# A change to a kernel

A Trainium2 kernel in raw Bass. Each change is traced through the code before it is run; then its result is given, and at the end why.

## The inputs

From the reference program:

~~~python
kernel_name = 'mk_adj_preln_d2_adj_r2_6a01e2'
_drawn_inputs = setup_inputs
def setup_inputs(seed: int=0):
    np.random.seed(seed)
    _w = jnp.asarray
    def _rec_inputs():
        import jax
        import jax.numpy as jnp
        _gk = jax.random.key(seed)
        x = -0.0005207 + 1.001 * jax.random.normal(jax.random.fold_in(_gk, 1), (8192, 128), jnp.float32)
        _a = jax.random.bernoulli(jax.random.fold_in(_gk, 2), 0.000488281, (8192, 8192))
        _a = jnp.logical_or(_a, jnp.swapaxes(_a, -1, -2))
        _a = jnp.logical_or(_a, jnp.eye(8192, dtype=bool))
        adj = _a.astype(jnp.int32)
        return (x, adj)
    x, adj = _rec_inputs()
    def _L0_gnn_setup():
        import jax, jax.numpy as jnp
        import numpy as np
        ALPHA = 0.2
        NEG_INF = -9000000000000000.0
        key = jax.random.key(seed)
        k1, k2, k3, k4 = jax.random.split(key, 4)
        N, F_in, F_out = (4096, 128, 128)
        x = jax.random.normal(k1, (N, F_in), dtype=jnp.float32)
        adj = jax.random.randint(k2, (N, N), 0, 2, dtype=jnp.int32)
        W = jax.random.normal(k3, (F_in, F_out), dtype=jnp.float32) * (1.0 / np.sqrt(F_in))
        a = jax.random.normal(k4, (2 * F_out, 1), dtype=jnp.float32) * 0.05
        return {'x': x, 'adj': adj, 'W': W, 'a': a}
    _L0_gnn_all = _L0_gnn_setup()
    _L0_gnn_in = {k: v for k, v in _L0_gnn_all.items() if k in ('W', 'a')}
    del _L0_gnn_all
    def _L1_gnn_setup():
        import math
        import jax, jax.numpy as jnp
        import numpy as np
        N = 4096
        F_IN = 128
        F_OUT = 128
        key = jax.random.key(seed)
        ks = jax.random.split(key, 9)
        s = 1.0 / math.sqrt(F_IN)
        return {'x': jax.random.normal(ks[0], (N, F_IN), dtype=jnp.float32), 'adj': jax.random.randint(ks[1], (N, N), 0, 2, dtype=jnp.int32), 'Wq': jax.random.uniform(ks[2], (F_OUT, F_IN), jnp.float32, -s, s), 'bq': jax.random.uniform(ks[3], (F_OUT,), jnp.float32, -s, s), 'Wk': jax.random.uniform(ks[4], (F_OUT, F_IN), jnp.float32, -s, s), 'bk': jax.random.uniform(ks[5], (F_OUT,), jnp.float32, -s, s), 'Wv': jax.random.uniform(ks[6], (F_OUT, F_IN), jnp.float32, -s, s), 'bv': jax.random.uniform(ks[7], (F_OUT,), jnp.float32, -s, s)}
    _L1_gnn_all = _L1_gnn_setup()
    _L1_gnn_in = {k: v for k, v in _L1_gnn_all.items() if k in ('Wq', 'bq', 'Wk', 'bk', 'Wv', 'bv')}
    del _L1_gnn_all
    return {'x': x, 'adj': adj, 'L0_gnn_W': _L0_gnn_in['W'], 'L0_gnn_a': _L0_gnn_in['a'], 'L1_gnn_Wq': _L1_gnn_in['Wq'], 'L1_gnn_bq': _L1_gnn_in['bq'], 'L1_gnn_Wk': _L1_gnn_in['Wk'], 'L1_gnn_bk': _L1_gnn_in['bk'], 'L1_gnn_Wv': _L1_gnn_in['Wv'], 'L1_gnn_bv': _L1_gnn_in['bv']}
def setup_inputs(seed=0):
    import zlib
    import numpy as np
    out = dict(_drawn_inputs(seed))
    spreads = {}
    factors = {'L1_gnn_Wq': 4.857, 'L1_gnn_bq': 8.0, 'L1_gnn_Wk': 4.468, 'L1_gnn_bk': 8.0}
    for name, (base, spread) in spreads.items():
        noise = np.random.default_rng([zlib.crc32(name.encode()), seed]).standard_normal(out[name].shape)
        drawn = base * np.exp(spread * noise) if base else spread * noise
        out[name] = jnp.asarray(drawn.astype(out[name].dtype))
    for name, factor in factors.items():
        out[name] = (out[name] * factor).astype(out[name].dtype)
    return out
~~~

## The kernel

This version passes the check below. Parts that the changes do not touch are left out, as marked.

~~~python
from contextlib import ExitStack
import concourse.bass as bass
from concourse import mybir
P = 128
F32 = mybir.dt.float32
F16 = mybir.dt.float16
BF16 = mybir.dt.bfloat16
I32 = mybir.dt.int32
U32 = mybir.dt.uint32
U16 = mybir.dt.uint16
ALU = mybir.AluOpType
ACT = mybir.ActivationFunctionType
# ... lines 13 to 20 left out
DEPTH = 3
ROUND = 1.5 * 2 ** 29
SLOTS = 24
REGULAR = 6
OVER = SLOTS - REGULAR
OWN = 1 + REGULAR
CHUNKS = 3
ROWS = OWN + CHUNKS
QCOLS = CHUNKS * 128
GROUP = 4
QUARTERS = 4
# ... lines 32 to 37 stand in the diff
    T = N // P
    G = T // GROUP
    SCALE = float(D) ** -0.5
    DE = D + 1
    QUARTER = N // QUARTERS
    x_tiles = x.rearrange("(t p) d -> p t d", p=P)
    out_tiles = out.rearrange("(t p) d -> p t d", p=P)
    col = lambda v: v.rearrange("(p o) -> p o", o=1)
    table0 = nc.dram_tensor("table0", [N + 1, WIDTH], F32, kind="Internal").ap()
    table1 = nc.dram_tensor("table1", [N + 1, D], F32, kind="Internal").ap()
    with ExitStack() as ctx:
        ARENA = 53000
        arena = ctx.enter_context(nc.sbuf_tensor("arena", [P, ARENA], F32))
# ... lines 51 to 53 left out
        def place(shape, dt=F32):
            count = 1
            for n in shape:
                count *= n
            words = -(-count * (2 if dt in (BF16, F16, U16) else 4) // 4)
# ... lines 59 to 64 left out
            v = v[:, 0:count]
# ... lines 66 to 70 left out
        X = place([T, D])
# ... lines 72 to 95 left out
        slot_all = place([T, CHUNKS])
        pad_all = place([T, 1 + SLOTS], BF16)
        iota_q = place([CHUNKS])
        iota_over = place([OVER])
        iota_odd = place([QCOLS], F16)
        mine = place([GROUP, QCOLS])
        dist = place([2, QCOLS], F16)
        hot = place([GROUP, CHUNKS, OVER])
        owned_list = place([GROUP, CHUNKS, DEALT])
# ... lines 105 to 108 left out
        weighted = place([CHUNKS, P])
# ... lines 110 to 113 left out
        slot_e = place([2, CHUNKS, OVER])
        S = place([2, 1 + SLOTS])
        neg_max = place([2, 1])
        gap = place([2, CHUNKS])
# ... lines 118 to 145 left out
        upto = place([P], BF16)
# ... lines 147 to 160 left out
        over16 = place([2], BF16)
        dealt = place([GROUP, DEALT])
        e10 = place([ROWS])
        picked = place([CHUNKS, OVER])
        ww = place([D + 2])
        stage = place([GROUP, D])
# ... lines 167 to 202 left out
        wrsum = place([1])
        wrrec = place([1])
        wAT = place([P])
        wz = place([D])
        wzneg = place([D])
        wzexp = place([D])
        wzpos = place([D])
        bank = lambda n: psum[:, n, :]
        V = [bank(0), bank(1)]
        deal_ps = [bank(2 + k)[:, 0:CHUNKS * DEALT].rearrange("p (c k) -> p c k", c=CHUNKS) for k in range(2)]
# ... lines 213 to 219 stand in the diff
        own_ps = [bank(k)[:, 0:CHUNKS * P].rearrange("p (c q) -> p c q", c=CHUNKS) for k in range(2)]
        uq_ps = [bank(2 + k)[:, 0:CHUNKS * DE].rearrange("p (c d) -> p c d", c=CHUNKS) for k in range(2)]
        h_col_ps = bank(7)[:, 0:P]
        u_ps = bank(7)[:, 128:128 + DE]
        accT_ps = [bank(4 + k)[:, 256:256 + P] for k in range(2)]
        o_ps = [bank(4 + k)[:, 384:384 + D] for k in range(2)]
        consts_in = sem("consts_in")
        x_in = [sem(f"x_in{k}") for k in range(4)]
        diag_in = sem("diag_in")
        pool_consts = sem("pool_consts")
# ... lines 230 to 251 left out
        top_done = sem("top_done")
        decoded = sem("decoded")
# ... lines 254 to 256 left out
        count_done = sem("count_done")
        count_kept = sem("count_kept")
        ends_done = sem("ends_done")
        split_done = sem("split_done")
        in_step = sem("in_step")
        mine_done = sem("mine_done")
        deal_done = sem("deal_done")
# ... lines 264 to 266 left out
        owned_done = sem("owned_done")
# ... lines 268 to 296 left out
        shift_done = sem("shift_done")
        stage_done = sem("stage_done")
        table1_in = sem("table1_in")
# ... lines 300 to 344 left out
        w_o_done = sem("w_o_done")
        w_z_done = sem("w_z_done")
        w_zneg_done = sem("w_zneg_done")
        w_zpos_done = sem("w_zpos_done")
        w_zexp_done = sem("w_zexp_done")
        w_y_done = sem("w_y_done")
        w_x_done = sem("w_x_done")
        WCH = 512
        WCHUNKS = N // WCH
        PER_QUARTER = max(QUARTER // WCH, 1)
        WTILES = WCH // P
# ... lines 356 to 363 stand in the diff
            return not isinstance(t, int) or 0 <= t - lag < T
        def at_least(eng, what, n):
            if not isinstance(n, int) or n > 0:
                eng.wait_ge(what, n)
        def unrolled(body, end):
            for g in range(end):
                body(g)
        def bodies(eng, body, lo, hi, end):
            for g in range(lo):
                body(g)
            with eng.Fori(lo, hi) as g:
# ... lines 375 to 381 left out
        def groups(eng, body):
            body(0, True, G == 1)
            with eng.Fori(1, G - 1) as g:
                body(g, False, False)
            body(G - 1, False, True)
        one = lambda v: v.rearrange("p (o k) -> p o k", o=1)
        @block.sync
        def _(sp):
            for k in range(4):
                sp.dma_start(X[:, 16 * k:16 * k + 16, :], x_tiles[:, 16 * k:16 * k + 16, :]).then_inc(x_in[k], 16)
            def load_adj(tile, k, q):
                sp.dma_start(adj_sb[:, k, q, :], adj[bass.ds(tile * P, P), q * QUARTER:(q + 1) * QUARTER])\
                  .then_inc(adj_in[k][q], 16)
            for n, w in enumerate((W, Wq, Wk, Wv)):
                sp.dma_start(weights[:, n, :], w).then_inc(consts_in, 16)
            for n, v in enumerate((a[0:D, :], a[D:2 * D, :], col(bq), col(bk))):
                sp.dma_start(cols[:, n:n + 1], v).then_inc(consts_in, 16)
            sp.dma_start(bvrow[0:1, :], bv.rearrange("(o d) -> o d", o=1)).then_inc(consts_in, 16)
            for n in range(2):
                for q in range(QUARTERS):
                    load_adj(n, n, q)
            def load_group(g):
                for b in range(GROUP):
                    s = g * GROUP + b
                    if live(s, -2):
# ... lines 407 to 413 stand in the diff
            bodies(sp, load_group, 4, 15, 19)
            sp.wait_ge(flag_done, 1)
            whole = sp.value_load(flag[0:1, 0:1], min_val=0, max_val=1)
            with sp.If(whole > 0):
                sp.wait_ge(x_done, T)
                sp.wait_ge(stage_done, T)
                sp.wait_ge(table1_in, 16 * G)
                sp.dma_start(X[:, :, :], x_tiles).then_inc(w_x_again, 16)
                for layer in range(2):
                    def load_whole(t, first):
                        for q in range(QUARTERS):
# ... lines 425 to 428 left out
                            sp.dma_start(wadj[:, q, :], adj[bass.ds(t * P, P), q * QUARTER:(q + 1) * QUARTER])\
# ... lines 430 to 432 left out
                sp.dma_start(out_tiles, X[:, :, :]).then_inc(out_written, 16)
                sp.wait_ge(out_written, 16)
            with sp.Else():
                sp.wait_ge(table1_in, 16 * G)
                def write_out(g):
                    sp.wait_ge(x_done, T + (g + 1) * GROUP)
                    sp.dma_start(out_tiles[:, bass.ds(g * GROUP, GROUP), :], X[:, bass.ds(g * GROUP, GROUP), :])\
                      .then_inc(out_written, 16)
                def own_rows(g):
                    for b in range(GROUP):
                        t = g * GROUP + b
                        sp.wait_ge(summed, T + t - 3)
                        sp.dma_start(Gt[:, b, 0, 0:D], table1[bass.ds(t * P + 1, P), :]).then_inc(self_in[b], 16)
                    if not isinstance(g, int) or g >= 2:
                        write_out(g - 2)
                bodies(sp, own_rows, 2, G, G)
                write_out(G - 2)
                write_out(G - 1)
                sp.wait_ge(out_written, 16 * G)
        @block.gpsimd
        def _(pool):
            small = dict(channel_multiplier=0, allow_small_or_imprecise_dtypes=True)
            scratch_u, scratch_p, scratch_q = hT[:, 0, 0:P], h_rows.rearrange("p a b d -> p (a b d)"), mine[:, 0, :]
# ... lines 456 to 472 left out
            nc.gpsimd.iota(iota_q[:, :], pattern=[[P, CHUNKS]], base=0, channel_multiplier=1,
# ... lines 474 to 484 left out
            for v in range(T):
# ... lines 486 to 488 left out
                for c in range(ROWS - 1):
                    pool.indirect_dma_start(Gt[:, v % GROUP, c + 1, :], None, table0,
                                            bass.IndirectOffsetOnAxis(idx_all[:, v, c:c + 1], 0))\
# ... lines 492 to 494 left out
            with pool.If(whole > 0):
                for layer in range(2):
                    with pool.Fori(0, WCHUNKS) as i:
                        pool.wait_ge(w_h_done, (i + 1) * WTILES + layer * T)
                        nc.gpsimd.tensor_copy(wH[:, bass.ds(i * WTILES, WTILES), :], wstage[:, :, :]).then_inc(w_h_kept, 1)
                    pool.wait_ge(w_ht_done, (layer + 1) * WCHUNKS)
                    def copy_rows(i, first):
                        if layer or not first:
                            pool.wait_ge(w_u_done, i + layer * T)
                        nc.gpsimd.tensor_copy(wrows[:, :], wHT[:, bass.ds(i * P, P)]).then_inc(w_rows_done, 1)
                    counted(pool, T, copy_rows)
            with pool.Else():
# ... lines 507 to 509 left out
                pool.wait_ge(table1_in, 16 * G)
                for t in range(T):
                    pool.wait_ge(summed, T + t - 3)
                    for c in range(ROWS - 1):
                        pool.indirect_dma_start(Gt[:, t % GROUP, c + 1, 0:D], None, table1,
                                                bass.IndirectOffsetOnAxis(idx_all[:, t, c:c + 1], 0))\
                            .then_inc(rows_in[t % GROUP], 16)
        @block.vector
        def _(dve):
# ... lines 519 to 525 left out
            nc.vector.tensor_copy(upto[:, :], hT[:, 0, 0:P]).then_inc(dve_consts, 1)
            nc.vector.tensor_scalar(iota_odd[:, :], mine[:, 0, :], 2.0, 1.0, ALU.mult, ALU.add).then_inc(dve_consts, 1)
# ... lines 528 to 531 left out
            for k in range(GROUP):
                nc.vector.tensor_copy(dealt[:, k, 0:P], ident[:, :]).then_inc(dve_consts, 1)
# ... lines 534 to 541 left out
            def hide_diag(tile, k):
                nc.vector.tensor_scalar(off_diag[:, k, :], ident16[:, :], neg_diag[:, bass.ds(tile, 1)], None, ALU.mult)\
# ... lines 544 to 561 left out
            for k in range(4):
                dve.wait_ge(x_in[k], 16)
                for n in range(16 * k, 16 * k + 16):
                    nc.vector.bn_stats(stats0[:, n, :], X[:, n, :]).then_inc(stats0_done, 1)
# ... lines 566 to 590 left out
            def keep_rows(i):
# ... lines 592 to 594 left out
                at_least(dve, table0_in[i % 4], 16 * (i // 4))
# ... lines 596 to 603 left out
            def decode(pair, k, tile):
                step = [0]
                def done(ins):
                    ins.then_inc(decoded, 1)
                    step[0] += 1
                def after(n):
                    dve.wait_ge(decoded, DECODE * pair + n)
                flat = words[:, k, :, :].rearrange("p n w -> p (n w)")
                high = lambda v: v.bitcast(U16).rearrange("p (n w h) -> p n w h", n=2, h=2)[:, :, :, 1]
                dve.wait_ge(top_done, tile + 2)
                done(nc.vector.tensor_scalar(moved[:, :], flat, ROUND, None, ALU.add))
                after(1)
                done(nc.vector.tensor_scalar(rounded[:, :], moved[:, :], -ROUND, None, ALU.add))
                after(2)
                done(nc.vector.tensor_single_scalar(tops[:, 0, :].bitcast(I32), rounded.bitcast(I32), 0x7F800000,
                                                    ALU.bitwise_and))
                done(nc.vector.tensor_tensor(node_base[:, :], flat, rounded[:, :], ALU.subtract))
                after(3)
                done(nc.vector.tensor_tensor(bits[:, 0, :], rounded[:, :], tops[:, 0, :], ALU.subtract))
                after(4)
                done(nc.vector.tensor_tensor(node_base.rearrange("p (n w) -> p n w", n=2), node_base.rearrange("p (n w) -> p n w", n=2),
                                             one(part_c).to_broadcast([P, 2, WORDS]), ALU.add))
                after(5)
                done(nc.vector.tensor_single_scalar(tops[:, 1, :].bitcast(I32), bits[:, 0, :].bitcast(I32), 0x7F800000,
                                                    ALU.bitwise_and))
                after(6)
                done(nc.vector.scalar_tensor_tensor(out=cand[:, :, 0:WORDS], in0=high(tops[:, 0, :]), scalar=4.0,
                                                    in1=node_base.rearrange("p (n w) -> p n w", n=2), op0=ALU.mult, op1=ALU.add))
                after(7)
                done(nc.vector.tensor_tensor(bits[:, 1, :], bits[:, 0, :], tops[:, 1, :], ALU.subtract))
                after(9)
                done(nc.vector.tensor_single_scalar(tops[:, 2, :].bitcast(I32), bits[:, 1, :].bitcast(I32), 0x7F800000,
                                                    ALU.bitwise_and))
                after(10)
                done(nc.vector.scalar_tensor_tensor(
                    out=second.rearrange("p n a w -> p n (a w)"),
                    in0=tops[:, 1:DEPTH, :].rearrange("p n w -> p (n w)").bitcast(U16)
                    .rearrange("p (n w h) -> p n w h", n=DEPTH - 1, h=2)[:, :, :, 1], scalar=4.0,
                    in1=one(node_base).to_broadcast([P, DEPTH - 1, 2 * WORDS]), op0=ALU.mult, op1=ALU.add))
                assert step[0] == DECODE, step
            def list_tile(tile, pair):
                k, to = tile % 2, dealt[:, tile % GROUP, LISTED:LISTED + SLOTS]
                dve.wait_ge(decoded, DECODE * (pair + 1))
                nc.vector.max(cand[:, k, WORDS:WORDS + 8], second[:, :, k, :]).then_inc(second_done, 1)
                dve.wait_ge(second_done, tile + 1)
                now = cand[:, k, :]
                for n in range(SLOTS // 8):
                    nc.vector.max(to[:, 8 * n:8 * n + 8], now).then_inc(list_top, 1)
                    if n + 1 < SLOTS // 8:
                        dve.wait_ge(list_top, SLOTS // 8 * tile + n + 1)
                        nc.vector.match_replace(cand2[:, n, :], to[:, 8 * n:8 * n + 8], now, -200000.0).then_inc(list_rest, 1)
                        dve.wait_ge(list_rest, (SLOTS // 8 - 1) * tile + n + 1)
                        now = cand2[:, n, :]
            def count(tile, r, pair):
                at = bass.ds(tile, 2)
                dve.wait_ge(list_top, SLOTS // 8 * (tile + 2))
                nc.vector.tensor_scalar(is_listed[:, :, :], dealt[:, r:r + 2, LISTED:LISTED + SLOTS], 0.0, None, ALU.is_gt)\
                  .then_inc(count_done, 1)
                dve.wait_ge(count_done, 4 * pair + 1)
                nc.vector.tensor_reduce(count_all[:, at], is_listed[:, :, :], AX.X, ALU.add).then_inc(count_done, 1)
                dve.wait_ge(count_done, 4 * pair + 2)
                nc.vector.tensor_scalar(over16[:, :], count_all[:, at], -float(REGULAR), 0.0, ALU.add, ALU.max)\
                  .then_inc(count_done, 1)
                nc.vector.tensor_scalar(len_all[:, at], count_all[:, at], -float(REGULAR), 0.0, ALU.add, ALU.max)\
                  .then_inc(count_done, 1)
                nc.vector.tensor_copy(dealt[:, r:r + 2, P:DEALT:DEALT - 1 - P], self_s1[:, at, :]).then_inc(count_kept, 1)
            def split(tile, r, pair):
                at = bass.ds(tile, 2)
                dve.wait_ge(ends_done, pair + 1)
                nc.vector.tensor_tensor(dealt[:, r:r + 2, LISTED + SLOTS], ends_ps, over16[:, :], ALU.subtract).then_inc(split_done, 1)
                nc.vector.scalar_tensor_tensor(out=mid_all[:, at], in0=ends_ps, scalar=-2.0, in1=over16[:, :],
                                               op0=ALU.mult, op1=ALU.add).then_inc(split_done, 1)
                nc.vector.tensor_scalar(end_all[:, at], ends_ps, 1.0, None, ALU.mult).then_inc(split_done, 1)
            def mark(v, b):
                dve.wait_ge(dist_done, v + 1)
                nc.vector.tensor_scalar(mine[:, b, :], dist[:, b % 2, :], len_all[:, v:v + 1], None, ALU.is_lt)\
                  .then_inc(mine_done, 1)
            PICK_STEPS = 5
            def pick(v, b):
                ps = owned_list[:, b, :, :]
                at = bass.ds(v, 1)
                cut = lambda w: w.rearrange("p o (c k) -> p (o c) k", k=1)
                def after(n):
                    dve.wait_ge(pick_done, PICK_STEPS * v + n)
                over = LISTED + REGULAR
                dve.wait_ge(owned_done, v + 1)
                nc.vector.tensor_tensor(slot_all[:, at, :], one(iota_q), one(ps[:, :, LISTED + SLOTS]), ALU.subtract)\
                  .then_inc(pick_done, 1)
                nc.vector.tensor_scalar(pad_all[:, at, :], one(dealt[:, b, P:LISTED + SLOTS]), 0.0, NEG, ALU.is_le, ALU.mult)\
                  .then_inc(pick_done, 1)
                after(1)
                nc.vector.tensor_tensor(hot[:, b, :, :], one(iota_over).to_broadcast([P, CHUNKS, OVER]),
                                        cut(slot_all[:, at, :]).to_broadcast([P, CHUNKS, OVER]), ALU.is_equal)\
                  .then_inc(pick_done, 1)
                after(3)
                nc.vector.tensor_tensor(picked[:, :, :], hot[:, b, :, :], ps[:, :, over:LISTED + SLOTS], ALU.mult)\
                  .then_inc(pick_done, 1)
                after(4)
                nc.vector.tensor_reduce(dealt[:, b, over:over + CHUNKS], picked[:, :, :], AX.X, ALU.add).then_inc(pick_done, 1)
                after(5)
                nc.vector.tensor_scalar(idx_all[:, v, :], dealt[:, b, LISTED:over + CHUNKS], 0.0, float(N), ALU.max, ALU.min)\
                  .then_inc(idx_done, 1)
# ... lines 706 to 721 left out
            def maxima(tt, k):
# ... lines 723 to 726 left out
                nc.vector.tensor_reduce(neg_max[:, k, :], S[:, k, :], AX.X, ALU.max, negate=True).then_inc(max_done, 1)
# ... lines 728 to 730 left out
            def weigh(tt, k, r):
                dve.wait_ge(p_done, 2 * tt + 2)
                dve.wait_ge(owned_done, tt + 1)
# ... lines 734 to 752 left out
            def finish(w, tt, k):
                at = bass.ds(w, 1)
                at_least(dve, x_done, tt - 1)
# ... lines 756 to 759 left out
                nc.vector.scalar_tensor_tensor(out=X[:, at, :], in0=y[:, k:k + 1, :], scalar=-1.0, in1=X[:, at, :],
                                               op0=ALU.add, op1=ALU.add).then_inc(x_done, 1)
            def measure(w, b):
                dve.wait_ge(x_done, w + 1)
                nc.vector.bn_stats(stats[:, b, :], X[:, bass.ds(w, 1), :]).then_inc(stats_done, 1)
# ... lines 765 to 777 left out
            def polish(g):
# ... lines 779 to 783 left out
                nc.vector.scalar_tensor_tensor(out=m_sq[:, :], in0=m_var[:, :], scalar=EPS, in1=m_sq[:, :],
                                               op0=ALU.add, op1=ALU.mult).then_inc(moment1, 1)
                after(7)
                nc.vector.tensor_scalar(m_sq[:, :], m_sq[:, :], -0.5, 1.5, ALU.mult, ALU.add).then_inc(moment1, 1)
                after(8)
                at_least(dve, stage_done, g * GROUP)
                nc.vector.tensor_tensor(m_rstd[:, :], m_root[:, :], m_sq[:, :], ALU.mult).then_inc(moment1, 1)
                after(9)
                nc.vector.scalar_tensor_tensor(out=m_shift[:, :], in0=m_sum[:, :], scalar=-0.5, in1=m_rstd[:, :],
                                               op0=ALU.mult, op1=ALU.mult).then_inc(shift_done, 1)
            def survey(g):
# ... lines 795 to 802 stand in the diff
                    if live(t, LATE):
# ... lines 804 to 811 stand in the diff
                        elif n < OWN and live(t, DONE):
# ... lines 813 to 818 stand in the diff
                        total(w, w % 2, D + 3)
                    if t < 3:
                        for i in range(12 * t, min(12 * t + 12, UNITS)):
                            keep_turned(i)
                            if i:
                                keep_rows(i - 1)
                        if t == 2:
# ... lines 826 to 847 stand in the diff
                        dve.wait_ge(bad_summed, 1)
                        nc.vector.tensor_scalar(flag[0:1, :], bad_ps, 0.5, None, ALU.is_gt).then_inc(flag_done, 1)
            def judge():
                dve.wait_ge(mask_done, QUARTERS * T)
                dve.wait_ge(split_done, 3 * PAIRS)
                nc.vector.tensor_reduce(sums[:, :], sum_all[:, :, :], AX.X, ALU.add).then_inc(bad_done, 1)
                nc.vector.tensor_tensor(counts[:, :], count_all[:, :], self_s1[:, :, 0], ALU.add).then_inc(bad_done, 1)
                nc.vector.tensor_scalar(is_over[:, :], end_all[:, :], float(QCOLS), None, ALU.is_gt).then_inc(bad_done, 1)
                dve.wait_ge(bad_done, 2)
                nc.vector.tensor_tensor(sums[:, :], sums[:, :], counts[:, :], ALU.not_equal).then_inc(bad_done, 1)
                nc.vector.tensor_scalar(is_bare[:, :], counts[:, :], 1.0, None, ALU.is_lt).then_inc(bad_done, 1)
                dve.wait_ge(bad_done, 5)
                nc.vector.tensor_reduce(bad[:, 0:1], sums[:, :], AX.X, ALU.max).then_inc(bad_done, 1)
                nc.vector.tensor_reduce(bad[:, 1:2], is_over[:, :], AX.X, ALU.max).then_inc(bad_done, 1)
                nc.vector.tensor_reduce(bad[:, 2:3], is_bare[:, :], AX.X, ALU.max).then_inc(bad_done, 1)
                dve.wait_ge(bad_done, 8)
                nc.vector.tensor_reduce(bad_row[:, :], bad[:, :], AX.X, ALU.max).then_inc(bad_done, 1)
# ... lines 865 to 867 left out
            with dve.If(whole > 0):
                def moments(nth):
                    with dve.Fori(0, T) as i:
                        dve.sem_inc(in_step, 1)
                        nc.vector.bn_stats(stats_w[:, bass.ds(i, 1), :], X[:, bass.ds(i, 1), :]).then_inc(w_stats_done, 1)
# ... lines 873 to 889 left out
                for layer in range(2):
# ... lines 891 to 896 left out
                    with dve.Fori(0, WCHUNKS) as i:
                        dve.wait_ge(w_h_turned, i + 1 + layer * WCHUNKS)
                        nc.vector.tensor_copy(wHT[:, bass.ds(i * WCH, WCH)], wpsT[0]).then_inc(w_ht_done, 1)
                    with dve.Fori(0, T) as i:
# ... lines 901 to 923 left out
                        nc.vector.tensor_reduce(wnmax[:, :], wpmax[:, :], AX.X, ALU.max).then_inc(w_pmax_done, 1)
# ... lines 925 to 941 left out
                        nc.vector.tensor_tensor(X[:, bass.ds(i, 1), :], X[:, bass.ds(i, 1), :],
                                                wzpos.rearrange("p (o d) -> p o d", o=1), ALU.add).then_inc(w_x_done, 1)
            with dve.Else():
                def prepare(t, b):
                    at = bass.ds(t, 1)
                    nc.vector.tensor_tensor(hot[:, b, :, :], one(iota_over).to_broadcast([P, CHUNKS, OVER]),
                                            slot_all[:, at, :].rearrange("p o (c k) -> p (o c) k", k=1)
                                            .to_broadcast([P, CHUNKS, OVER]), ALU.is_equal).then_inc(hot_done, 1)
                    dve.wait_ge(dist_done, T + t + 1)
                    nc.vector.tensor_scalar(mine[:, b, :], dist[:, b % 2, :], len_all[:, at], None, ALU.is_lt)\
                      .then_inc(mine_done, 1)
# ... lines 953 to 956 left out
                def score1(u, b, k, n):
                    dve.wait_ge(rows_in[b], 16 * (ROWS - 1) * n)
                    dve.wait_ge(self_in[b], 16 * (n - G))
                    dve.wait_ge(own_done, u + 1)
                    for c in range(CHUNKS):
# ... lines 962 to 971 left out
                def attend(g):
                    for b in range(GROUP):
# ... lines 974 to 978 left out
                        if live(t, 2):
                            score1(t - 2, r, k, G + g + (b - 2) // GROUP + 1)
# ... lines 981 to 997 left out
                unrolled(attend, G + 1)
        @block.scalar
        def _(act):
# ... lines 1001 to 1005 left out
            def read_quarter(tile, k, q, nth):
                act.wait_ge(adj_in[k][q], 16 * nth)
                nc.scalar.activation(mask[:, k, q * QUARTER:(q + 1) * QUARTER], adj_sb[:, k, q, :], ACT.Relu,
                                     accum_out=sum_all[:, bass.ds(tile, 1), q:q + 1].rearrange("p o c -> p (o c)"))\
                  .then_inc(mask_done, 1)
            def start_rows(i):
                at_least(act, h_turned, i - 1)
                for n in range(2):
                    m = 2 * i + n
                    nc.scalar.activation(h_rows[:, i % 2, n, :], X[:, m, :], ACT.Relu, bias=shift[:, m:m + 1],
# ... lines 1016 to 1026 left out
            def post(tt, k, src):
                act.wait_ge(rinv_done, tt + 1)
                nc.scalar.activation(pos[:, k, :], src, ACT.Relu, scale=rinv[:, k, :])
# ... lines 1030 to 1034 left out
                act.wait_ge(gap_done, tt + 1)
                nc.scalar.activation(p10[:, k, OWN:ROWS], gap[:, k, :], ACT.Exp).then_inc(p_done, 1)
            def survey(g):
                for b in range(GROUP):
                    t = g * GROUP + b
                    u, v, w = t - LATE, t - PICK, t - DONE
                    def quarter(q):
                        m = t + 2 if q == 0 else t + 1
                        if m < T:
                            if q == 0:
                                act.wait_ge(packed, m - 1)
# ... lines 1046 to 1056 stand in the diff
                        nc.scalar.activation(owned_list[:, v % GROUP, :, :], deal_ps[v % 2], ACT.Identity).then_inc(owned_done, 1)
                    if live(t, LATE):
                        prob_rows(u, u % 2)
                    if live(t, DONE):
                        post(w, w % 2, acc_sb[:, w % 2, 0:D])
                    if live(t, NORM):
                        o = t - NORM
                        at_least(act, self_turned, o - GROUP + 1)
                        nc.scalar.activation(Gt[:, o % GROUP, 0, 0:D], X[:, o, :], ACT.Relu, bias=shift[:, o:o + 1],
                                             scale=rstd[:, o:o + 1]).then_inc(self_h_done, 1)
                    if live(t, TURN):
                        o = t - TURN
                        act.wait_ge(self_turned, o + 1)
                        at_least(act, self_done, o)
                        nc.scalar.activation(self_hT[:, :], self_turned_ps[o % 2], ACT.Identity).then_inc(self_hT_done, 1)
                    quarter(3)
# ... lines 1073 to 1089 stand in the diff
            act.wait_ge(flag_done, 1)
            whole = act.value_load(flag[0:1, 0:1], min_val=0, max_val=1)
            with act.If(whole > 0):
                def rows_h(m, to, signal):
                    nc.scalar.activation(to, X[:, bass.ds(m, 1), :], ACT.Relu, bias=shift_w[:, bass.ds(m, 1)],
                                         scale=rstd_w[:, bass.ds(m, 1)]).then_inc(signal, 1)
                for layer in range(2):
                    base = layer * T
                    def freed(i, layer=layer):
                        act.wait_ge(w_h_kept, i + layer * WCHUNKS)
                        act.wait_ge(w_h_turned, i + layer * WCHUNKS)
# ... lines 1101 to 1103 left out
                    def stage_group(g, first, last):
# ... lines 1105 to 1129 left out
            with act.Else():
                def weigh_owners(tt, k, r):
                    act.wait_ge(p_done, 2 * tt + 2)
                    act.wait_ge(owned_done, tt + 1)
                    act.wait_ge(acc_done, tt)
                    for c in range(CHUNKS):
                        last = nc.scalar.activation(weighted[:, c, :], owned[:, r, c, :], ACT.Identity,
                                                    scale=p10[:, k, OWN + c:OWN + c + 1])
                    last.then_inc(weighted_done, 1)
                act.wait_ge(mine_done, T)
                measure_spans(0)
                def attend(g):
                    for b in range(GROUP):
                        t = g * GROUP + b
                        k = b % 2
                        if live(t, -1):
                            if t >= 1:
                                act.wait_ge(mine_done, T + t)
# ... lines 1148 to 1152 left out
                        if live(t, 1):
                            act.wait_ge(own_done, t)
                            nc.scalar.activation(owned[:, (b - 1) % GROUP, :, :], own_ps[(b - 1) % 2], ACT.Identity)\
                              .then_inc(owned_done, 1)
# ... lines 1157 to 1164 left out
                        if live(t, 4):
                            act.wait_ge(o_done, t - 3)
                            nc.scalar.activation(pos[:, k, :], o_ps[k], ACT.Relu)
# ... lines 1168 to 1171 left out
                unrolled(attend, G + 1)
        @block.tensor
        def _(pe):
# ... lines 1175 to 1193 left out
            def pack_end(tile, k, n, seg):
                pe.wait_ge(off_done, tile + 1)
                hide = shifted[:, seg, :] if isinstance(seg, int) else \
                    shifted[:, bass.ds(seg, 1), :].rearrange("p o d -> p (o d)")
# ... lines 1198 to 1202 left out
            def turn_rows(i):
                at_least(pe, hT_done, i - 1)
                pe.wait_ge(h_done, 2 * i + 2)
                for n in range(2):
                    last = nc.tensor.transpose(bank(2 + i % 2)[:, n * P:(n + 1) * P],
                                               h_rows[:, i % 2, n, :], ident[:, :])
                last.then_inc(h_turned, 1)
            def project_rows(i):
                pe.wait_ge(hT_done, i + 1)
                at_least(pe, wh_kept, i - 1)
                for n in range(2):
                    last = nc.tensor.matmul(bank(4 + i % 2)[:, n * (D + 2):(n + 1) * (D + 2)], hT[:, i % 2, n * P:(n + 1) * P],
                                            ww[:, :], start=True, stop=True)
                last.then_inc(wh_done, 1)
            def scatter(tt, k, r):
                pe.wait_ge(slot_e_done, tt + 1)
                pe.wait_ge(owned_done, tt + 1)
                for c in range(CHUNKS):
                    last = nc.tensor.matmul(by_slot_ps[k], owned[:, r, c, :], slot_e[:, k, c, :], start=(c == 0),
                                            stop=(c == CHUNKS - 1))
                last.then_inc(scattered, 1)
            def spread_max(tt, k, r):
                pe.wait_ge(max_done, tt + 1)
                for c in range(CHUNKS):
                    last = nc.tensor.matmul(max_ps[k][:, c:c + 1], mine[:, r, c * P:(c + 1) * P], neg_max[:, k, :],
                                            start=True, stop=True)
                last.then_inc(max_spread, 1)
            def sum_up(tt, k, r, width):
                pe.wait_ge(weighted_done, tt + 1)
                for c in range(CHUNKS):
                    last = nc.tensor.matmul(acc_ps[k][:, 0:width], weighted[:, c, :], Gt[:, r, OWN + c, 0:width],
                                            start=(c == 0), stop=(c == CHUNKS - 1))
                last.then_inc(acc_done, 1)
            def survey(g):
                for b in range(GROUP):
                    t = g * GROUP + b
# ... lines 1239 to 1251 stand in the diff
                    if live(t, TURN):
                        o = t - TURN
                        pe.wait_ge(self_h_done, o + 1)
                        at_least(pe, summed, o - 2)
                        nc.tensor.transpose(self_turned_ps[o % 2], Gt[:, o % GROUP, 0, 0:D], ident[:, :]).then_inc(self_turned, 1)
# ... lines 1257 to 1262 stand in the diff
                        pack(t + 1, (b + 1) % 2, range(8, SEGS))
                        pack_end(t + 1, (b + 1) % 2, (b + 1) % GROUP, g + (b + 1) // GROUP)
                    if t < 3:
                        for i in range(12 * t, min(12 * t + 12, UNITS)):
                            turn_rows(i)
                            if i:
                                project_rows(i - 1)
                        if t == 2:
                            project_rows(UNITS - 1)
                    if live(t, TURN):
                        o = t - TURN
                        pe.wait_ge(self_hT_done, o + 1)
                        if o >= 1:
                            pe.wait_ge(e_done, 3 * (o - 1) + 1)
# ... lines 1277 to 1285 stand in the diff
                        nc.tensor.matmul(bank(2)[:, 480:481], ones[:, 0:P], bad_row[:, :], start=True, stop=True)\
                          .then_inc(bad_summed, 1)
            unrolled(survey, 19)
            pe.wait_ge(flag_done, 1)
            whole = pe.value_load(flag[0:1, 0:1], min_val=0, max_val=1)
            with pe.If(whole > 0):
                for layer in range(2):
                    base = layer * T
                    def turn_chunk(i, first):
                        pe.wait_ge(w_h_done, (i + 1) * WTILES + base)
                        if layer or not first:
                            pe.wait_ge(w_ht_done, i + layer * WCHUNKS)
                        for n in range(WTILES):
                            last = nc.tensor.transpose(wpsT[0][:, n * P:(n + 1) * P], wstage[:, n, :], ident[:, :])
                        last.then_inc(w_h_turned, 1)
# ... lines 1301 to 1303 left out
                    with pe.Fori(0, T) as i:
# ... lines 1305 to 1316 left out
                        def weigh(c):
                            pe.wait_ge(w_pt_done, WCHUNKS * t + c + 1)
                            for n in range(WTILES):
                                last = nc.tensor.matmul(bank(4)[:, 0:P], wH[:, c * WTILES + n, :],
                                                        wPT[:, c % 2, n * P:(n + 1) * P], start=(c == 0 and n == 0),
                                                        stop=(c == WCHUNKS - 1 and n == WTILES - 1))
                            last.then_inc(w_pt_used, 1)
                        for c in range(WCHUNKS):
                            if c >= 2:
                                pe.wait_ge(w_pt_done, WCHUNKS * t + c - 1)
                            for n in range(WTILES):
                                at = c * WCH + n * P
                                last = nc.tensor.transpose(wpsT[c % 2][:, n * P:(n + 1) * P], wS[:, at:at + P], ident[:, :])
                            last.then_inc(w_p_turned, 1)
# ... lines 1331 to 1338 left out
            with pe.Else():
                def attend(g):
                    for b in range(GROUP):
                        t = g * GROUP + b
                        r, k = (b - 2) % GROUP, b % 2
                        if live(t, 3):
                            at_least(pe, post_done, T + t - 4)
# ... lines 1346 to 1349 left out
                        if live(t, 1):
                            j, m = (b - 1) % GROUP, (b - 1) % 2
                            pe.wait_ge(mine_done, T + t)
                            pe.wait_ge(u_kept, t)
                            for c in range(CHUNKS):
                                mine_c = mine[:, j, c * P:(c + 1) * P]
                                nc.tensor.matmul(own_ps[m][:, c, :], mine_c, ident[:, :], start=True, stop=True)
                                last = nc.tensor.matmul(uq_ps[m][:, c, :], mine_c, u_row[:, j, P:], start=True, stop=True)
                            last.then_inc(own_done, 1)
                        if live(t, 0):
                            pe.wait_ge(self_in[b], 16 * (g + 1))
                            at_least(pe, u_kept, t)
# ... lines 1362 to 1373 left out
                unrolled(attend, G + 1)
# ... lines 1375 to 1393 left out
~~~

## The check

Each version is built for the chip and then run in the instruction-level simulator with its race detector on. The run must end, and the outputs must be finite and agree with the reference within bounds. A version can fail by a data race, a semaphore race, a deadlock, NaN or inf, wrong values, a read of memory that it has not written, or a refusal by the build. The simulator fills memory that was never written with NaN and refuses most reads of bytes that still belong to an earlier tile.

## Change 1, to the kernel above

~~~diff
--- before.py
+++ after.py
@@ -32,6 +32,7 @@
 WIDTH = 132
 LISTED = 129
 DEALT = 155
+MARK = 4
 def two_layer_graph_attention(nc, x, adj, W, a, Wq, bq, Wk, bk, Wv, bv, out):
     N, D = x.shape
     assert D == P and N == SEGS * 512
@@ -213,7 +214,7 @@
         acc_ps = [bank(4), bank(5)]
         by_slot_ps = [bank(6)[:, 32 * k:32 * k + OVER] for k in range(2)]
         max_ps = [bank(6)[:, 64 + 8 * k:64 + 8 * k + CHUNKS] for k in range(2)]
-        ends_ps = bank(7)[:, 0:2]
+        ends_ps = bank(6)[:, 96:98]
         bad_ps = bank(2)[0:1, 480:481]
         self_ps = [bank(7)[:, 4 + (D + 2) * k:4 + (D + 2) * (k + 1)] for k in range(2)]
         self_turned_ps = [bank(5 - k)[:, 256:256 + P] for k in range(2)]
@@ -356,8 +357,8 @@
         wpsS = [bank(0), bank(1)]
         wpsT = [bank(2), bank(3)]
         block = ctx.enter_context(nc.Block())
-        PICK, LATE, DONE = 3, 6, 7
-        NORM, TURN = 4, 5
+        PICK, LATE, DONE = 2, 5, 6
+        NORM, TURN = 3, 4
         PAIRS = T // 2
         UNITS = T // 2
         def live(t, lag):
@@ -407,7 +408,7 @@
                         for q in range(QUARTERS):
                             sp.wait_ge(mask_done, QUARTERS * s + q + 1)
                             load_adj(s + 2, b % 2, q)
-                    if b == 2 and (not isinstance(g, int) or 0 <= g - 3 < G):
+                    if b == 1 and (not isinstance(g, int) or 0 <= g - 3 < G):
                         sp.wait_ge(stage_done, (g - 2) * GROUP)
                         sp.dma_start(table1[1:N + 1, :].rearrange("(t p) d -> p t d", p=P)
                                      [:, bass.ds((g - 3) * GROUP, GROUP), :], stage[:, :, :]).then_inc(table1_in, 16)
@@ -795,8 +796,6 @@
                 for b in range(GROUP):
                     t = g * GROUP + b
                     u, v, w = t - LATE, t - PICK, t - DONE
-                    if b % 2 and live(t, 3):
-                        split(t - 3, (t - 3) % GROUP, (t - 3) // 2)
                     if live(t, -1):
                         at_least(dve, packed, t)
                         hide_diag(t + 1, (b + 1) % 2)
@@ -804,8 +803,8 @@
                         score0(u, u % 2, u % GROUP, u // GROUP + 1)
                     if live(t, DONE):
                         weigh(w, w % 2, w % GROUP)
-                    if live(t, PICK):
-                        mark(v, v % GROUP)
+                    if b % 2 == 0 and live(t, PICK):
+                        split(v, v % GROUP, v // 2)
                     for n in range(PARTS):
                         if n == 0 and live(t, DONE):
                             add_self(w, w % 2)
@@ -813,6 +812,8 @@
                             add_slot(w, w % 2, w % GROUP, n, D + 3)
                         if live(t, 0):
                             extract(t, b, n)
+                        if n == MARK and live(t, PICK):
+                            mark(v, v % GROUP)
                     if live(t, LATE):
                         maxima(u, u % 2)
                     if live(t, DONE):
@@ -826,22 +827,21 @@
                             keep_rows(UNITS - 1)
                     if live(t, PICK):
                         pick(v, v % GROUP)
-                    if live(t, 1):
-                        pair = (t - 1) // 2
-                        if b % 2:
-                            decode(pair, pair % 2, t - 1)
-                        list_tile(t - 1, pair)
-                        if b % 2 == 0:
-                            count(t - 2, (t - 2) % GROUP, pair)
                     if live(t, DONE):
                         finish(w, w, w % 2)
                         measure(w, w % GROUP)
                     if live(t, LATE):
                         below(u, u % 2)
-                    if b == 3 and 0 <= g - 2 < G:
+                    if b == 2 and 0 <= g - 2 < G:
                         polish(g - 2)
-                    if b == 2 and 0 <= g - 2 < G:
+                    if b == 1 and 0 <= g - 2 < G:
                         moments(g - 2)
+                    if b % 2 and live(t, 0):
+                        pair = t // 2
+                        decode(pair, pair % 2, t - 1)
+                        list_tile(t - 1, pair)
+                        list_tile(t, pair)
+                        count(t - 1, (t - 1) % GROUP, pair)
                     if t == T + 3:
                         judge()
                     if t == T + 5:
@@ -1046,11 +1046,11 @@
                             read_quarter(m, m % 2, q, m // 2 + 1)
                     if live(t, DONE):
                         prob_over(w, w % 2)
+                    quarter(1)
                     if live(t, PICK):
                         act.wait_ge(split_done, 3 * (v // 2 + 1))
                         at_least(act, mine_done, v - 1)
                         measure_spans(v)
-                    quarter(1)
                     quarter(2)
                     if live(t, PICK):
                         act.wait_ge(deal_done, v + 1)
@@ -1073,17 +1073,18 @@
                     if t < 3:
                         for i in range(12 * t, min(12 * t + 12, UNITS)):
                             start_rows(i)
-                    if b == 3 and 0 <= g - 2 < G:
+                    if b == 2 and 0 <= g - 2 < G:
                         act.wait_ge(moment1, 9 * (g - 2) + 5)
                         nc.scalar.activation(m_root[:, :], m_var[:, :], ACT.Ln, bias=eps[:, 0:1]).then_inc(root_done, 1)
                         act.wait_ge(root_done, 2 * (g - 2) + 1)
                         nc.scalar.activation(m_root[:, :], m_root[:, :], ACT.Exp, scale=-0.5).then_inc(root_done, 1)
-                    if b < 2 and 0 <= g - 3 < G:
-                        if b == 0:
-                            act.wait_ge(shift_done, g - 2)
-                            at_least(act, table1_in, 16 * (g - 3))
-                        for n in (2 * b, 2 * b + 1):
-                            nc.scalar.activation(stage[:, n:n + 1, :], X[:, bass.ds((g - 3) * GROUP + n, 1), :], ACT.Relu,
+                    f = g - 2 if b == 3 else g - 3
+                    if b in (0, 3) and 0 <= f < G:
+                        if b == 3:
+                            act.wait_ge(shift_done, f + 1)
+                            at_least(act, table1_in, 16 * f)
+                        for n in ((0, 1) if b == 3 else (2, 3)):
+                            nc.scalar.activation(stage[:, n:n + 1, :], X[:, bass.ds(f * GROUP + n, 1), :], ACT.Relu,
                                                  bias=m_shift[:, n:n + 1], scale=m_rstd[:, n:n + 1]).then_inc(stage_done, 1)
                     quarter(0)
             unrolled(survey, 19)
@@ -1239,13 +1240,9 @@
                     u, v, w = t - LATE, t - PICK, t - DONE
                     if live(t, LATE):
                         scatter(u, u % 2, u % GROUP)
-                    if live(t, PICK):
-                        pe.wait_ge(mine_done, v + 1)
-                        at_least(pe, owned_done, v - 1)
-                        for c in range(CHUNKS):
-                            last = nc.tensor.matmul(deal_ps[v % 2][:, c, :], mine[:, v % GROUP, c * P:(c + 1) * P],
-                                                    dealt[:, v % GROUP, :], start=True, stop=True)
-                        last.then_inc(deal_done, 1)
+                    if b % 2 == 0 and live(t, PICK):
+                        pe.wait_ge(count_done, 4 * (v // 2 + 1))
+                        nc.tensor.matmul(ends_ps, upto[:, :], over16[:, :], start=True, stop=True).then_inc(ends_done, 1)
                     if live(t, DONE):
                         at_least(pe, summed, w - 1)
                         sum_up(w, w % 2, w % GROUP, D + 3)
@@ -1257,6 +1254,13 @@
                     if live(t, -1):
                         at_least(pe, top_done, t)
                         pack(t + 1, (b + 1) % 2, range(0, 8))
+                    if live(t, PICK):
+                        pe.wait_ge(mine_done, v + 1)
+                        at_least(pe, owned_done, v - 1)
+                        for c in range(CHUNKS):
+                            last = nc.tensor.matmul(deal_ps[v % 2][:, c, :], mine[:, v % GROUP, c * P:(c + 1) * P],
+                                                    dealt[:, v % GROUP, :], start=True, stop=True)
+                        last.then_inc(deal_done, 1)
                     if live(t, LATE):
                         spread_max(u, u % 2, u % GROUP)
                     if live(t, -1):
@@ -1277,9 +1281,6 @@
                         if o >= 2:
                             pe.wait_ge(chained, OWN * (o - 2) + 1)
                         nc.tensor.matmul(self_ps[o % 2], self_hT[:, :], ww[:, :], start=True, stop=True).then_inc(self_done, 1)
-                    if b % 2 == 0 and live(t, 2):
-                        pe.wait_ge(count_done, 4 * (t // 2))
-                        nc.tensor.matmul(ends_ps, upto[:, :], over16[:, :], start=True, stop=True).then_inc(ends_done, 1)
                     if t == T + 4:
                         pe.wait_ge(bad_done, 9)
                         pe.wait_ge(owned_done, T)
~~~

### Trace

1. The hunks in order.
- `MARK = 4`: a position inside the `PARTS` loop.
- `ends_ps`: bank 7 columns 0:2 to bank 6 columns 96:98.
- Lags: `PICK, LATE, DONE` 3, 6, 7 to 2, 5, 6; `NORM, TURN` 4, 5 to 3, 4.
- SP: the `table1` store goes from b == 2 to b == 1.
- Vector: `split` moves to even t with tile t-2; `mark` moves into the part loop; `polish` and `moments` come one step earlier; `decode`, two `list_tile` calls and `count` run at odd t.
- Scalar: `quarter(1)` goes before `measure_spans`; root at b == 2; `stage` halves at b == 3 and b == 0.
- Tensor: the ends matmul goes near the top of even steps; the deal goes between the two halves of `pack`.

2. Space of `ends_ps`. Bank 6 holds `by_slot_ps` at 0:18 and 32:50, and `max_ps` at 64:67 and 72:75. Columns 96:98 are free. The matmul still writes fp32 PSUM, and `split` reads one PSUM input per instruction. Its `start=True` clears the bits of the whole bank, as the Trainium skill's PSUM page says. The only group of several matmuls in bank 6 is `scatter`, whose three are issued together, so no open group is cut.

3. Can the ends matmul meet a Vector access to bank 6? The PSUM page makes this a bank matter, not one of addresses. At t = 6, PE runs `scatter(1)`, which waits `slot_e_done` 2, then ends for pair 2, which waits `count_done` 12. `score0(1)` on Vector comes after the step-5 `below(0)`, so the older reads of `max_ps` precede `scatter`. Vector then meets `split(4)`, which waits `ends_done` 3, before `maxima(1)`. The read of `by_slot_ps` is in left-out lines; if it is in `maxima`, it falls after the ends matmul. The next PE write to the bank is `spread_max(1)`, which waits `max_done` 2, and `maxima` follows `split` on Vector. At t = 2 and 4 nothing else uses the bank, and `scatter(0)` at t = 5 waits `slot_e_done`, after `split(2)`. Closed in both directions.

4. Counts of a pair. At t = 1, `decode(0, 0, 0)` waits `top_done` 2, met by `extract` of tile 1 earlier in this step. `list_tile(0)` and `list_tile(1)` bring `list_top` to 6; `count(0)` waits 3·2 = 6. `count_done` becomes 4. At t = 2 PE waits 4·(0+1) = 4, `ends_done` is 1, `split(0)` waits 1, and `split_done` is 3. ACT `measure_spans(0)` waits 3. At t = 3, v = 1 waits 3 again. Middle: t = 33 counts pair 16 to 68; t = 34, v = 32, waits 68. Last: t = 63 counts pair 31 to 128; t = 64, v = 62, gives `split_done` 96 = 3·`PAIRS`, which `judge` at t = 67 wants.

5. Overwrites around the pair. `over16` is rewritten at t = 3 after `split(0)` waited `ends_done` 1, so PE has read it. `ends_ps` is rewritten at t = 4 after `count_done` 8, issued behind `split(0)`. The `dealt` slots of tiles t-1 and t last belonged to t-5 and t-4; `pick(t-4)` at step t-2 waited `owned_done`, hence the deal matmul was done. `cand2` is reused by the second `list_tile` only after `list_top` waits that cover the former reads. Column 153 written by `split` reaches the deal through `split_done`, `dist_done` and `mine_done`.

6. Does the early `count(0)` at t = 1 read `self_s1` before it exists? The writer is in left-out lines. If the s1 column comes from `keep_rows`, `keep_rows(0)` runs at t = 0, and the whole `t < 3` block of step 1 precedes `count`. Nothing printed contradicts that.

7. Deal at t = 2 now coincides with the row setup. `deal_ps[0]` is bank 2, columns 0:465; `turn_rows(24)` writes bank 2, columns 0:256, in that same step. The earlier reads by `keep_turned(22)` belong to Vector step 1, and the deal waits `mine_done` 1 from `mark(0)` in step 2. Afterwards, may `turn_rows(24)` overwrite the deal before ACT copies it? It waits `h_done` 50, from `start_rows(24)`, and ACT issues `owned_list` for v = 0 ahead of that; the Trainium skill gives ScalarE a strict FIFO queue. FIFO issue alone does not prove completion. However, `turn_rows(24)` reads `h_rows` produced by later activations on that same in-order pipe. Unit 25 uses bank 3, first dealt at t = 3 behind `mark(1)`. The suspicion closes on that dependence.

8. Banks 4 and 5. `project_rows` covers columns 0:260 and `self_turned_ps` starts at 256. The first transpose is now at t = 4; PE step 3 has waited `mine_done` 2, and Vector step 3 follows `keep_rows(31)` in step 2. o = t-4 and w = t-6 share parity, so `5 - k` still picks the bank opposite `acc_ps`.

9. Rings of four. `mark(v)` takes slot (t-2)%4, last used by tile t-6, whose `spread_max` ran at t-1. `owned_list` for v overwrites tile w = t-6's slot: the deal waits `mine_done`, and `mark` stands after `weigh(w)`. The differences among PICK, LATE, DONE, NORM and TURN are unchanged, so `Gt` lifetimes keep their distances.

10. Cycle hunt at a middle even step. Vector `split` needs PE ends; PE needs only `scatter` before it, fed by `score0`. ACT runs `quarter(1)` of t+1, then `measure_spans`. Vector `mark` at n = 4 needs `dist_done`; extracts 0 to 3 need tile t, packed in step t-1. PE `pack(t+1, range(0, 8))` needs `top_done` t and, with four segments per quarter, quarters 0 and 1: quarter 0 was read in step t-1, and quarter 1 stands before any ACT wait on the deal. The deal then needs `mine_done`; ACT `quarter(2)` precedes its `deal_done` wait; `spread_max` and the second pack half follow. No cycle. `PARTS` is left out, but `elif n < OWN` with OWN = 7 implies that parts reach past 4.

11. Polish. w = 4(g-2)+3 is measured at t = 4g+1, the b == 1 where `moments(g-2)` follows `measure`. At b == 2 ACT makes the root and `polish` consumes it. At b == 3 ACT waits `shift_done` f+1 and `table1_in` 16·f: f stores, the last issued by SP at b == 1 of the same group. Rows 2 and 3 are staged at b == 0 of the next group, making `stage_done` 4(f+1), the value SP awaits at its b == 1. SP issues tile 4g+2 at b == 0, before that wait, so ACT's `quarter(0)` cannot starve. The next `polish` waits `stage_done` 4(f+1) before touching `m_rstd`. Last: f = 15, b == 3 of g = 17 and b == 0 of g = 18, inside 19 groups.

12. Weighing: every printed count matches, bank 6 is ordered both ways and no cycle appears. The riskiest new access is the deal into bank 2 at t = 2 beside `turn_rows`; `pe.wait_ge(h_done, 2 * i + 2)` closes it. What remains is in hidden lines: the writer of `self_s1`, and the bodies of `maxima` and `below`. The forecast is a pass.

Verdict before the run: it passes the check (chance of passing: 82 in 100).

### Result

The version passed the check. It also gave the right result on a Trainium2 chip.

## Why change 1 passed

A near version failed with a data race:

~~~text
RaceCondition: Single-core race (core 0)
READ(arena) without proper synchronization with prior op WRITE(arena) which is DVE instruction #225, but this READ is only synchronized with DVE instructions through #223.
Prior Instruction I-4786 : DVE TensorScalarPtr wait:S[top_done]>=2 out=[dt.float32@arena_set+49816:[[53000, 128], [1, 128]]] in=[dt.float32@arena_set+49560:[[53000, 128], [1, 128]], 805306368] op0=AluOpType.add reverse0=False op1=AluOpType.bypass reverse1=False apply_transpose=False is_tensor_scalar_addr=False is_scalar_tensor_tensor=False is_tensor_tensor_scan=False negate_second_output=False  update:S[decoded]++1
[cut]
~~~

From that version to this one:

~~~diff
--- before.py
+++ after.py
@@ -826,11 +826,4 @@
                         if t == 2:
                             keep_rows(UNITS - 1)
-                    if live(t, 1):
-                        pair = (t - 1) // 2
-                        if b % 2:
-                            decode(pair, pair % 2, t - 1)
-                        list_tile(t - 1, pair)
-                        if b % 2 == 0:
-                            count(t - 2, (t - 2) % GROUP, pair)
                     if live(t, PICK):
                         pick(v, v % GROUP)
~~~

The easiest thing to break was the count of `decoded`. In `decode`, every later step waits with `dve.wait_ge(decoded, DECODE * pair + n)`, and the printed body makes 11 `done(...)` increments, held to `DECODE` by its assert. Those waits mean something only if `decode` runs once per pair. Here the sole call is under `if b % 2 and live(t, 0)`. At t = 1 it takes pair 0 from 0 to 11, at t = 3 pair 1 from 11 to 22, and so on.

The near version kept the old `if live(t, 1)` block as well, which also calls `decode(0, 0, 0)` at t = 1. The second call starts with `decoded` already bound for 11, so its `after(1)` can be met by the first call's increments. The message fits: a DVE add of 805306368, which is `ROUND`, waiting `top_done` 2 and incrementing `decoded`, is the write of `moved`. A later read is ordered only through #223 while that write is #225. The reader is cut off; likely it is the second call's add of `-ROUND` into `rounded`.

The rule comes from the code's counts and the message. The VectorE page agrees that the per-op DRAIN does not make a same-engine read-after-write safe, and that a semaphore removes the stale read. Deleting the old block restores one call per pair.

The trace in hindsight. The forecast was right. No step fully decides it: step 4 follows the pair through `list_top`, `count_done` and `split_done`, but neither counts `decoded` nor asks what the removed block would do if it stayed, which is the near version's fault.

Step 10 is false in "extracts 0 to 3": `extract(t, b, n)` precedes `if n == MARK` in the same trip, so extracts 0 to 4 come before `mark`. The conclusion survives, since all need tile t.

Step 6 guesses the writer of `self_s1`; step 3 rests partly on the hidden bodies of `maxima` and `below`; step 10 infers that `PARTS` exceeds 4. The simulator pass supports these for the simulator, and the separate chip run gave the right result.

To carry over. When a block that increments a semaphore moves to another place in a loop, check that the old call is gone and count its increments per pair against the absolute waits such as `DECODE * pair + n`.
